# Prologue of the two-batch front end: ordering the second layernorm's output against the first batch's transposes

A Trainium2 kernel in raw Bass, reviewed for correctness before it was run.

## The reference

~~~python
import numpy as np
import jax
import jax.numpy as jnp
def _softmax(x, axis=-1):
    return jax.nn.softmax(x, axis=axis)
def _gelu(x):
    return jax.nn.gelu(x, approximate=True)
def _silu(x):
    return jax.nn.silu(x)
def _sigmoid(x):
    return jax.nn.sigmoid(x)
def _layernorm(x, axis=-1, eps=1e-05):
    m = jnp.mean(x, axis=axis, keepdims=True)
    v = jnp.var(x, axis=axis, keepdims=True)
    return (x - m) / jnp.sqrt(v + eps)
def _scatter_add(tgt, idx, src, axis=0):
    return tgt.at[idx].add(src)
def _segment_sum(src, seg, n):
    return jax.ops.segment_sum(src, seg, n)
kernel_name = 'mk_lm_tower_d1_tok_ids1024_r4_d7b0c0'
def setup_inputs(seed: int=0):
    np.random.seed(seed)
    _w = jnp.asarray
    def _rec_inputs():
        import jax
        import jax.numpy as jnp
        _rk = jax.random.key(seed)
        x = jax.random.randint(jax.random.fold_in(_rk, 1), (16, 128), 0, 249989, jnp.int32)
        return x
    x = _rec_inputs()
    def _L0_tok_setup():
        import jax, jax.numpy as jnp
        import numpy as np
        N_CLASSES = 62500
        IN_FEATURES = 256
        CUTOFFS = [0, 2500, 15000, 47500, N_CLASSES]
        TAIL_HSZ = [64, 64, 16]
        def _adaptive_input(tokens, head_emb, head_w, tail_embs, tail_lins):
            shape = tokens.shape
            flat = tokens.reshape(-1)
            idx0 = jnp.clip(flat, 0, CUTOFFS[1] - 1)
            out = jnp.einsum('nh,dh->nd', head_emb[idx0], head_w)
            mask0 = flat < CUTOFFS[1]
            out = jnp.where(mask0[:, None], out, 0.0)
            for i, (emb, lin) in enumerate(zip(tail_embs, tail_lins)):
                low, high = (CUTOFFS[i + 1], CUTOFFS[i + 2])
                idx = jnp.clip(flat - low, 0, high - low - 1)
                proj = jnp.einsum('nh,hd->nd', emb[idx], lin)
                mask = (flat >= low) & (flat < high)
                out = jnp.where(mask[:, None], proj, out)
            return out.reshape(*shape, IN_FEATURES)
        key = jax.random.key(seed)
        ks = jax.random.split(key, 10)
        tokens = jax.random.randint(ks[0], (8, 1024), 0, N_CLASSES)
        s = 0.02
        head_emb = jax.random.normal(ks[1], (CUTOFFS[1], IN_FEATURES), jnp.float32) * s
        head_w = jax.random.normal(ks[2], (IN_FEATURES, IN_FEATURES), jnp.float32) * s
        tail_emb0 = jax.random.normal(ks[3], (CUTOFFS[2] - CUTOFFS[1], TAIL_HSZ[0]), jnp.float32) * s
        tail_lin0 = jax.random.normal(ks[4], (TAIL_HSZ[0], IN_FEATURES), jnp.float32) * s
        tail_emb1 = jax.random.normal(ks[5], (CUTOFFS[3] - CUTOFFS[2], TAIL_HSZ[1]), jnp.float32) * s
        tail_lin1 = jax.random.normal(ks[6], (TAIL_HSZ[1], IN_FEATURES), jnp.float32) * s
        tail_emb2 = jax.random.normal(ks[7], (CUTOFFS[4] - CUTOFFS[3], TAIL_HSZ[2]), jnp.float32) * s
        tail_lin2 = jax.random.normal(ks[8], (TAIL_HSZ[2], IN_FEATURES), jnp.float32) * s
        return {'tokens': tokens, 'head_emb': head_emb, 'head_w': head_w, 'tail_emb0': tail_emb0, 'tail_lin0': tail_lin0, 'tail_emb1': tail_emb1, 'tail_lin1': tail_lin1, 'tail_emb2': tail_emb2, 'tail_lin2': tail_lin2}
    _L0_tok_all = _L0_tok_setup()
    _L0_tok_in = {k: v for k, v in _L0_tok_all.items() if k in ('head_emb', 'head_w', 'tail_emb0', 'tail_lin0', 'tail_emb1', 'tail_lin1', 'tail_emb2', 'tail_lin2')}
    del _L0_tok_all
    def _L0_attn_setup():
        import math
        import jax, jax.numpy as jnp
        import numpy as np
        B, L, D_MODEL, N_HEADS = (4, 1024, 256, 16)
        HEAD_DIM = D_MODEL // N_HEADS
        NUM_LANDMARKS = 128
        def _split_heads(t):
            b, l, _ = t.shape
            return t.reshape(b, l, N_HEADS, HEAD_DIM).transpose(0, 2, 1, 3)
        def _iterative_inv(mat, n_iter=6):
            I = jnp.eye(mat.shape[-1], dtype=mat.dtype)
            K = mat
            V = K.swapaxes(-1, -2) / jnp.max(jnp.sum(K, axis=-2))
            for _ in range(n_iter):
                KV = jnp.matmul(K, V)
                V = jnp.matmul(0.25 * V, 13.0 * I - jnp.matmul(KV, 15.0 * I - jnp.matmul(KV, 7.0 * I - KV)))
            return V
        key = jax.random.key(seed)
        ks = jax.random.split(key, 7)
        s = 1.0 / math.sqrt(D_MODEL)
        return {'x': jax.random.normal(ks[0], (B, L, D_MODEL), dtype=jnp.float32), 'Wq': jax.random.uniform(ks[1], (D_MODEL, D_MODEL), jnp.float32, -s, s), 'bq': jax.random.uniform(ks[2], (D_MODEL,), jnp.float32, -s, s), 'Wk': jax.random.uniform(ks[3], (D_MODEL, D_MODEL), jnp.float32, -s, s), 'bk': jax.random.uniform(ks[4], (D_MODEL,), jnp.float32, -s, s), 'Wv': jax.random.uniform(ks[5], (D_MODEL, D_MODEL), jnp.float32, -s, s), 'bv': jax.random.uniform(ks[6], (D_MODEL,), jnp.float32, -s, s)}
    _L0_attn_all = _L0_attn_setup()
    _L0_attn_in = {k: v for k, v in _L0_attn_all.items() if k in ('Wq', 'bq', 'Wk', 'bk', 'Wv', 'bv')}
    del _L0_attn_all
    def _L0_ffn_setup():
        import jax, jax.numpy as jnp
        import numpy as np
        B, S, D_MODEL, D_HIDDEN = (4, 512, 256, 1024)
        def act_quant(x):
            scale = 127.0 / jnp.clip(jnp.max(jnp.abs(x), axis=-1, keepdims=True), 1e-05)
            return jnp.clip(jnp.round(x * scale), -128, 127) / scale
        def weight_quant(w):
            scale = 1.0 / jnp.clip(jnp.mean(jnp.abs(w)), 1e-05)
            return jnp.clip(jnp.round(w * scale), -1, 1) / scale
        def bit_linear(x, w):
            xq = x + jax.lax.stop_gradient(act_quant(x) - x)
            wq = w + jax.lax.stop_gradient(weight_quant(w) - w)
            return jnp.einsum('bsd,hd->bsh', xq, wq)
        def depthwise_conv1d(x_bcl, w, b):
            y = jax.lax.conv_general_dilated(x_bcl, w, window_strides=(1,), padding=[(1, 1)], dimension_numbers=('NCH', 'OIH', 'NCH'), feature_group_count=x_bcl.shape[1])
            return y + b[None, :, None]
        key = jax.random.key(seed)
        ks = jax.random.split(key, 5)
        lim1 = 1.0 / np.sqrt(D_MODEL)
        lim2 = 1.0 / np.sqrt(D_HIDDEN)
        limc = 1.0 / np.sqrt(3.0)
        return {'x': jax.random.normal(ks[0], (B, S, D_MODEL), dtype=jnp.float32), 'w1': jax.random.uniform(ks[1], (D_HIDDEN, D_MODEL), jnp.float32, -lim1, lim1), 'conv_w': jax.random.uniform(ks[2], (D_HIDDEN, 1, 3), jnp.float32, -limc, limc), 'conv_b': jax.random.uniform(ks[3], (D_HIDDEN,), jnp.float32, -limc, limc), 'w2': jax.random.uniform(ks[4], (D_MODEL, D_HIDDEN), jnp.float32, -lim2, lim2)}
    _L0_ffn_all = _L0_ffn_setup()
    _L0_ffn_in = {k: v for k, v in _L0_ffn_all.items() if k in ('w1', 'conv_w', 'conv_b', 'w2')}
    del _L0_ffn_all
    return {'x': x, 'L0_tok_head_emb': _L0_tok_in['head_emb'], 'L0_tok_head_w': _L0_tok_in['head_w'], 'L0_tok_tail_emb0': _L0_tok_in['tail_emb0'], 'L0_tok_tail_lin0': _L0_tok_in['tail_lin0'], 'L0_tok_tail_emb1': _L0_tok_in['tail_emb1'], 'L0_tok_tail_lin1': _L0_tok_in['tail_lin1'], 'L0_tok_tail_emb2': _L0_tok_in['tail_emb2'], 'L0_tok_tail_lin2': _L0_tok_in['tail_lin2'], 'L0_attn_Wq': _L0_attn_in['Wq'], 'L0_attn_bq': _L0_attn_in['bq'], 'L0_attn_Wk': _L0_attn_in['Wk'], 'L0_attn_bk': _L0_attn_in['bk'], 'L0_attn_Wv': _L0_attn_in['Wv'], 'L0_attn_bv': _L0_attn_in['bv'], 'L0_ffn_w1': _L0_ffn_in['w1'], 'L0_ffn_conv_w': _L0_ffn_in['conv_w'], 'L0_ffn_conv_b': _L0_ffn_in['conv_b'], 'L0_ffn_w2': _L0_ffn_in['w2']}
def reference(x, L0_tok_head_emb, L0_tok_head_w, L0_tok_tail_emb0, L0_tok_tail_lin0, L0_tok_tail_emb1, L0_tok_tail_lin1, L0_tok_tail_emb2, L0_tok_tail_lin2, L0_attn_Wq, L0_attn_bq, L0_attn_Wk, L0_attn_bk, L0_attn_Wv, L0_attn_bv, L0_ffn_w1, L0_ffn_conv_w, L0_ffn_conv_b, L0_ffn_w2):
    import jax
    import jax.numpy as jnp
    def _L0_tok_ref(tokens, head_emb, head_w, tail_emb0, tail_lin0, tail_emb1, tail_lin1, tail_emb2, tail_lin2):
        import jax, jax.numpy as jnp
        import numpy as np
        N_CLASSES = 62500
        IN_FEATURES = 256
        CUTOFFS = [0, 2500, 15000, 47500, N_CLASSES]
        TAIL_HSZ = [64, 64, 16]
        def _adaptive_input(tokens, head_emb, head_w, tail_embs, tail_lins):
            shape = tokens.shape
            flat = tokens.reshape(-1)
            idx0 = jnp.clip(flat, 0, CUTOFFS[1] - 1)
            out = jnp.einsum('nh,dh->nd', head_emb[idx0], head_w)
            mask0 = flat < CUTOFFS[1]
            out = jnp.where(mask0[:, None], out, 0.0)
            for i, (emb, lin) in enumerate(zip(tail_embs, tail_lins)):
                low, high = (CUTOFFS[i + 1], CUTOFFS[i + 2])
                idx = jnp.clip(flat - low, 0, high - low - 1)
                proj = jnp.einsum('nh,hd->nd', emb[idx], lin)
                mask = (flat >= low) & (flat < high)
                out = jnp.where(mask[:, None], proj, out)
            return out.reshape(*shape, IN_FEATURES)
        return _adaptive_input(tokens, head_emb, head_w, (tail_emb0, tail_emb1, tail_emb2), (tail_lin0, tail_lin1, tail_lin2))
    def _L0_attn_ref(x, Wq, bq, Wk, bk, Wv, bv):
        import math
        import jax, jax.numpy as jnp
        import numpy as np
        B, L, D_MODEL, N_HEADS = (4, 1024, 256, 16)
        HEAD_DIM = D_MODEL // N_HEADS
        NUM_LANDMARKS = 128
        def _split_heads(t):
            b, l, _ = t.shape
            return t.reshape(b, l, N_HEADS, HEAD_DIM).transpose(0, 2, 1, 3)
        def _iterative_inv(mat, n_iter=6):
            I = jnp.eye(mat.shape[-1], dtype=mat.dtype)
            K = mat
            V = K.swapaxes(-1, -2) / jnp.max(jnp.sum(K, axis=-2))
            for _ in range(n_iter):
                KV = jnp.matmul(K, V)
                V = jnp.matmul(0.25 * V, 13.0 * I - jnp.matmul(KV, 15.0 * I - jnp.matmul(KV, 7.0 * I - KV)))
            return V
        Q = _split_heads(x @ Wq.T + bq)
        K = _split_heads(x @ Wk.T + bk)
        V = _split_heads(x @ Wv.T + bv)
        b, h, l, d = Q.shape
        scale = 1.0 / math.sqrt(math.sqrt(HEAD_DIM))
        Q = Q * scale
        K = K * scale
        seg = l // NUM_LANDMARKS
        Q_lm = Q.reshape(b, h, NUM_LANDMARKS, seg, d).mean(axis=-2)
        K_lm = K.reshape(b, h, NUM_LANDMARKS, seg, d).mean(axis=-2)
        kernel_1 = jax.nn.softmax(jnp.einsum('bhld,bhmd->bhlm', Q, K_lm), axis=-1)
        kernel_2 = jax.nn.softmax(jnp.einsum('bhmd,bhnd->bhmn', Q_lm, K_lm), axis=-1)
        kernel_3 = jax.nn.softmax(jnp.einsum('bhmd,bhld->bhml', Q_lm, K), axis=-1)
        X = jnp.matmul(jnp.matmul(kernel_1, _iterative_inv(kernel_2)), jnp.matmul(kernel_3, V))
        out = X.transpose(0, 2, 1, 3).reshape(b, l, h * d)
        return out
    def _L0_ffn_ref(x, w1, conv_w, conv_b, w2):
        import jax, jax.numpy as jnp
        import numpy as np
        B, S, D_MODEL, D_HIDDEN = (4, 512, 256, 1024)
        def act_quant(x):
            scale = 127.0 / jnp.clip(jnp.max(jnp.abs(x), axis=-1, keepdims=True), 1e-05)
            return jnp.clip(jnp.round(x * scale), -128, 127) / scale
        def weight_quant(w):
            scale = 1.0 / jnp.clip(jnp.mean(jnp.abs(w)), 1e-05)
            return jnp.clip(jnp.round(w * scale), -1, 1) / scale
        def bit_linear(x, w):
            xq = x + jax.lax.stop_gradient(act_quant(x) - x)
            wq = w + jax.lax.stop_gradient(weight_quant(w) - w)
            return jnp.einsum('bsd,hd->bsh', xq, wq)
        def depthwise_conv1d(x_bcl, w, b):
            y = jax.lax.conv_general_dilated(x_bcl, w, window_strides=(1,), padding=[(1, 1)], dimension_numbers=('NCH', 'OIH', 'NCH'), feature_group_count=x_bcl.shape[1])
            return y + b[None, :, None]
        h = bit_linear(x, w1)
        h = depthwise_conv1d(h.transpose(0, 2, 1), conv_w, conv_b)
        h = h.transpose(0, 2, 1)
        h = jax.nn.silu(h)
        return bit_linear(h, w2)
    h = _L0_tok_ref(x, L0_tok_head_emb, L0_tok_head_w, L0_tok_tail_emb0, L0_tok_tail_lin0, L0_tok_tail_emb1, L0_tok_tail_lin1, L0_tok_tail_emb2, L0_tok_tail_lin2)
    h = h + _L0_attn_ref(_layernorm(h, axis=-1), L0_attn_Wq, L0_attn_bq, L0_attn_Wk, L0_attn_bk, L0_attn_Wv, L0_attn_bv)
    h = h + _L0_ffn_ref(_layernorm(h, axis=-1), L0_ffn_w1, L0_ffn_conv_w, L0_ffn_conv_b, L0_ffn_w2)
    return h
_drawn_inputs = setup_inputs
def setup_inputs(seed=0):
    import zlib
    import numpy as np
    out = dict(_drawn_inputs(seed))
    spreads = {}
    factors = {'L0_attn_Wq': 4.572, 'L0_attn_bq': 4.839, 'L0_attn_Wk': 3.934, 'L0_attn_bk': 8.0}
    for name, (base, spread) in spreads.items():
        noise = np.random.default_rng([zlib.crc32(name.encode()), seed]).standard_normal(out[name].shape)
        drawn = base * np.exp(spread * noise) if base else spread * noise
        out[name] = jnp.asarray(drawn.astype(out[name].dtype))
    for name, factor in factors.items():
        out[name] = (out[name] * factor).astype(out[name].dtype)
    return out
~~~

## The kernel before

This version failed with a data race:

~~~text
RaceCondition: Single-core race (core 0)
WRITE(space) without proper synchronization with prior op READ(space) which is PE instruction #53, but this WRITE is only synchronized with PE instructions through #52.
Prior Instruction I-304 :  PE Matmult wait:S[xhat_ready]>=1 out=[dt.float32@one2_set:[[512, 128], [1, 128]]] in=[dt.float32@ident_set:[[128, 128], [1, 128]], dt.float32@space_set+3728:[[10176, 128], [1, 128]]] start_tensor_calc=True stop_tensor_calc=True is_transpose=True tile_size=(128, 128) tile_position=(0, 0) 
Current Instruction I-2245 : DVE TensorScalarPtr wait:S[ln_steps]>=22 out=[dt.float32@space_set+3728:[[10176, 128], [1, 256]]] in=[dt.float32@pair1_set:[[1024, 128], [1, 256]], dt.float32@mv_set:[[2, 128], [1, 1]], dt.float32@rstd_set+3:[[4, 128], [1, 1]]] op0=AluOpType.subtract reverse0=False op1=AluOpType.mult reverse1=False apply_transpose=False is_tensor_scalar_addr=False is_scalar_tensor_tensor=False is_tensor_tensor_scan=False negate_second_output=False  update:S[xhat_ready]++1
~~~

Parts that the change does not touch are left out, as marked.

~~~python
from contextlib import ExitStack
import concourse.bass as bass
from concourse import mybir
ALU = mybir.AluOpType
ACT = mybir.ActivationFunctionType
AX = mybir.AxisListType
F32 = mybir.dt.float32
BF16 = mybir.dt.bfloat16
I32 = mybir.dt.int32
NB = 16
L = 128
D = 256
KC = D // 128
NH = 16
HD = D // NH
NG = 4
GH = NH // NG
GW = GH * L
SV = L + HD
SW = L + 2 * HD
HID = 1024
HC = HID // 128
CUTS = [0, 2500, 15000, 47500, 62500]
WIDTHS = [256, 64, 64, 16]
COLS = [0, 256, 320, 384, 400]
EC = [128, 128, 128, 16]
NITER = 6
WARM = 36
LN_EPS = 1e-5
RSQRT_BITS = float(0x5F3759DF - 0x80000000)
FAR = float(1 << 24)
MAGIC = 1.5 * 2.0 ** 23
def lm_tower(nc, tok, head_emb, tail_emb0, tail_emb1, tail_emb2, wcat, wq, wk, wv, bq, bk, bv,
             w1, w2, conv_w, conv_b, out):
    tables = [head_emb, tail_emb0, tail_emb1, tail_emb2]
    with ExitStack() as ctx:
        def sb(name, shape, dt=F32):
            return ctx.enter_context(nc.sbuf_tensor(name, shape, dt))
        def sem(name):
            return ctx.enter_context(nc.semaphore(name))
# ... lines 41 to 93 left out
        S = buf1[:, :].rearrange("p (j i l) -> p j i l", j=NG, i=GH)
        E = S
# ... lines 96 to 98 left out
        Q = buf2[:, 0:NG * GW].rearrange("p (j i l) -> p j i l", j=NG, i=GH)
# ... lines 100 to 109 left out
        W = carve("B", [128, NG, GH, L])
# ... lines 111 to 131 left out
        bank = [ctx.enter_context(nc.psum_tensor(f"bank{k}", [128, 512], F32)) for k in range(4)]
        pair1 = ctx.enter_context(nc.psum_tensor("pair1", [128, 2, 512], F32))
        one1 = ctx.enter_context(nc.psum_tensor("one1", [128, 512], F32))
        one2 = ctx.enter_context(nc.psum_tensor("one2", [128, 512], F32))
        def emb_of(n):
            return buf2[:, 0:COLS[-1]] if isinstance(n, int) and n == 1 else emb
        def front_of(n):
            return pair1[:, 0, :] if isinstance(n, int) and n == 1 else one2
        tok_loaded = sem("tok_loaded")
        wa_loaded = sem("wa_loaded")
# ... lines 142 to 161 left out
        xhat_ready = sem("xhat_ready")
        xT_ready = sem("xT_ready")
        xT_copied = sem("xT_copied")
        qk_ready = sem("qk_ready")
# ... lines 166 to 215 left out
        h_dram = nc.dram_tensor("h_dram", (NB, L, D), F32, kind="Internal").ap()
# ... lines 217 to 224 left out
        N_WA, N_WB = 2, 6
        IT = NITER - 1
# ... lines 227 to 264 left out
        def _(pool):
            def prepare(b):
                pool.wait_ge(embT_ready, 1 if isinstance(b, int) else b)
                nc.gpsimd.tensor_copy(idx_now[:, :], idx_all[:, bass.ds(b, 1), :].rearrange("p a t -> p (a t)")).then_inc(pool_steps, 1)
                nc.gpsimd.memset(emb[:, :], 0.0).then_inc(pool_steps, 1)
                pool.wait_ge(pool_steps, 2 * b)
            def gather(b):
                dst, loaded = emb_of(b), emb1_loaded if isinstance(b, int) and b == 1 else emb_loaded
                idx = idx_all[:, b, :] if isinstance(b, int) and b < 2 else idx_now[:, :]
                for t in range(4):
                    nc.gpsimd.indirect_dma_start(
# ... lines 276 to 296 left out
            def body(b, more=True):
# ... lines 298 to 302 left out
                if more:
                    gather(b + 3)
                if not (isinstance(b, int) and b == NB - 1):
                    divide(b + 1, 0)
            with pool.Fori(0, NB - 2) as b:
# ... lines 308 to 312 left out
        def _(pe):
            def front_embT(n):
                front, emb = front_of(n), emb_of(n)
                if isinstance(n, int) and n == 1:
                    pe.wait_ge(emb1_loaded, 64)
                elif isinstance(n, int) and n == 0:
                    pe.wait_ge(emb_loaded, 64)
                else:
                    pe.wait_ge(emb_loaded, 64 * n)
                if not (isinstance(n, int) and n < 2):
                    pe.wait_ge(v_copied, n)
                for c in range(4):
# ... lines 325 to 332 left out
            def front_xT(n):
                front = front_of(n)
                pe.wait_ge(xhat_ready, n + 1)
                for c in range(KC):
                    mm = pe.transpose(front[:, c * L:(c + 1) * L], xhat[:, c * 128:(c + 1) * 128], ident[:, :])
                mm.then_inc(xT_ready, 1)
            def front_qk(n):
                front = front_of(n)
# ... lines 341 to 353 left out
            def scores(n, t, groups=range(NG)):
                if t == 0 and groups[0] == 0:
                    pe.wait_ge(qk_copied, n + 1)
                    if not (isinstance(n, int) and n == 0):
                        pe.wait_ge(exp_ready, NG * n)
                for j in groups:
# ... lines 360 to 371 left out
            def gram(b, par, j):
# ... lines 373 to 375 left out
                elif j == 3:
                    pe.wait_ge(gy_copied_v, 2 * b + 1)
                elif not (isinstance(b, int) and b == 0):
                    pe.wait_ge(gy_copied_v, 2 * b)
                for i in range(GH):
# ... lines 381 to 401 left out
            def body(b, par, ahead=True):
                n = b + 2
                last = isinstance(b, int) and b == NB - 1
                transpose_s(b, 0)
                if not last:
# ... lines 407 to 437 left out
            def q_step(b, it, g):
                if it == 0:
                    pe.wait_ge(e0_ready, NG * b + g + 1)
                    if not (isinstance(b, int) and b == 0):
                        pe.wait_ge(e6_copied, NG * (b - 1) + g + 1)
                else:
# ... lines 444 to 489 left out
            def weight_sum(k):
                pe.wait_ge(wq_steps, 5 * k + 1)
                pe.matmul(one2[:, k:k + 1], ones[:, :], wsum[:, k:k + 1], start=True, stop=True).then_inc(wsum_ready, 1)
            def batch(b, ff=True):
                f = b - 1
                for it in range(NITER):
                    for g in range(NG):
                        q_step(b, it, g)
                        if ff and it == 0:
                            ey_step(f, g)
                        if ff and (it, g) == (2, 3):
                            ff_inputs(f)
                        if not ff and it in (2, 4) and g == 3:
                            weight_sum(it // 2 - 1)
                    for g in range(NG):
                        p_step(b, it, g)
                        if ff and it == 0:
                            ey_step(f, NG + g)
                        if ff and (it, g) == (2, 0):
                            ff_hidden(f)
                        if ff and (it, g) == (4, 1):
                            ff_max(f)
                        if ff and (it, g) == (4, 3):
                            ff_rows(f)
                        if ff and (it, g) == (5, 3):
                            ff_out(f)
            batch(0, ff=False)
            with pe.Fori(1, NB) as b:
                batch(b)
            for k in range(2 * NG):
                ey_step(NB - 1, k)
            ff_inputs(NB - 1)
            ff_hidden(NB - 1)
            ff_max(NB - 1)
            ff_rows(NB - 1)
            ff_out(NB - 1)
        @block.scalar
        def _(sc):
            def embT_copy(n):
                front = front_of(n)
                sc.wait_ge(embT_ready, n + 1)
                sc.activation(embT[:, 0:3, :], front[:, 0:3 * L].rearrange("p (c l) -> p c l", c=3), ACT.Copy)
                sc.activation(embT[0:16, 3, :], front[0:16, 3 * L:4 * L], ACT.Copy).then_inc(embT_copied, 1)
            def xT_copy(n):
                front = front_of(n)
                sc.wait_ge(xT_ready, n + 1)
                sc.activation(xT[:, :, :], front[:, 0:KC * L].rearrange("p (c l) -> p c l", c=KC), ACT.Copy).then_inc(xT_copied, 1)
            def exps(b, j):
                sc.wait_ge(max_ready, NG * b + j + 1)
                for i in range(GH):
                    ins = sc.activation(S[:, j, i, :], bank[j][:, i * L:(i + 1) * L], ACT.Exp, bias=nmax[:, j, i:i + 1],
                                        accum_out=rsum[:, j, i:i + 1])
                ins.then_inc(exp_ready, 1)
            def st_copy(b, j):
                sc.wait_ge(st_ready, NG * b + j + 1)
                sc.activation(stv[:, j, :, HD:HD + L], one1[:, :].rearrange("p (i l) -> p i l", i=GH), ACT.Copy).then_inc(st_copied, 1)
            def gy_copy_a(b, par, j):
                sc.wait_ge(gy_ready, NG * b + j + 1)
                g, ys = gy_views(b, par, j)
                sc.activation(g[0], g[1], ACT.Copy)
                for y in ys:
                    ins = sc.activation(y[0], y[1], ACT.Copy)
                ins.then_inc(gy_copied_a, 1)
            embT_copy(0)
            embT_copy(1)
            xT_copy(0)
            xT_copy(1)
            exps(0, 0)
            exps(0, 1)
            exps(0, 2)
            def body(b, par, ahead=True):
                n = b + 2
                last = isinstance(b, int) and b == NB - 1
                if last:
                    exps(b, 3)
                st_copy(b, 0)
                if not last:
                    exps(b, 3)
                st_copy(b, 1)
                if ahead:
                    embT_copy(n)
                    st_copy(b, 2)
                    gy_copy_a(b, par, 0)
                    gy_copy_a(b, par, 1)
                    st_copy(b, 3)
                    xT_copy(n)
                    exps(b + 1, 0)
                    exps(b + 1, 1)
                    exps(b + 1, 2)
                elif not last:
                    gy_copy_a(b, par, 0)
                    exps(b + 1, 0)
                    st_copy(b, 2)
                    gy_copy_a(b, par, 1)
                    exps(b + 1, 1)
                    st_copy(b, 3)
                    exps(b + 1, 2)
                else:
                    gy_copy_a(b, par, 0)
                    st_copy(b, 2)
                    gy_copy_a(b, par, 1)
                    st_copy(b, 3)
            with sc.Fori(0, NB - 2, 2) as b:
                body(b, 0)
                body(b + 1, 1)
            body(NB - 2, 0, ahead=False)
            body(NB - 1, 1, ahead=False)
            sc.wait_ge(e0_ready, 1)
            sc.activation(warm[:, :], ninvc[:, :], ACT.Silu)
            def q_copy(b, it, g):
                sc.wait_ge(q_ready, NG * (NITER * b + it) + g + 1)
                sc.activation(Q[:, g, :, :], bank[g][:, :].rearrange("p (i l) -> p i l", i=GH), ACT.Copy).then_inc(q_copied, 1)
            def e_copy(b, it, g):
                sc.wait_ge(e_ready, NG * (IT * b + it) + g + 1)
                sc.activation(E[:, g, :, :], bank[g][:, :].rearrange("p (i l) -> p i l", i=GH), ACT.Copy, scale=0.25).then_inc(e_copied, 1)
            def e6_copy(b, g):
                sc.wait_ge(e6_ready, NG * b + g + 1)
                sc.activation(E6[:, g, :, :], bank[g][:, :].rearrange("p (i l) -> p i l", i=GH), ACT.Copy, scale=0.25).then_inc(e6_copied, 1)
            def ff_inputs(f):
                sc.wait_ge(aT_ready, f + 1)
                sc.activation(aT[:, :, :], one2[:, 0:KC * L // 2].bitcast(BF16).rearrange("p (c l) -> p c l", c=KC), ACT.Copy).then_inc(aT_copied, 1)
                sc.wait_ge(g1_ready, f + 1)
                sc.activation(rowsc[:, 0, :], one1[:, 256:256 + L], ACT.Copy).then_inc(g1_copied, 1)
            def ff_silu(f, half):
                sc.wait_ge(conv_ready, 2 * f + half + 1)
                a = act[:, 4 * half:4 * half + 4, :]
                ins = sc.activation(a, a, ACT.Silu)
                if half == 1:
                    ins.then_inc(silu_ready, 1)
            def ff_rows(f):
                sc.wait_ge(s2row_ready, f + 1)
                sc.activation(rowsc[:, 1, :], one2[:, 128:128 + L], ACT.Copy).then_inc(s2row_copied, 1)
            def batch(b, ff=True):
                f = b - 1
                for it in range(NITER):
                    for g in range(NG):
                        q_copy(b, it, g)
                        if ff and it == 4 and g < 2:
                            ff_silu(f, g)
                    if ff and it == 2:
                        ff_inputs(f)
                    for g in range(NG):
                        if it < IT:
                            e_copy(b, it, g)
                        else:
                            e6_copy(b, g)
                    if ff and it == 4:
                        ff_rows(f)
            batch(0, ff=False)
            with sc.Fori(1, NB) as b:
                batch(b)
            ff_inputs(NB - 1)
            ff_silu(NB - 1, 0)
            ff_silu(NB - 1, 1)
            ff_rows(NB - 1)
        @block.vector
        def _(dve):
            dve.wait_ge(tok_loaded, 16)
            dve.tensor_copy(tok_f[:, :], tok_i[:, :]).then_inc(idx_steps, 1)
            dve.wait_ge(idx_steps, 1)
            dve.tensor_scalar(rel_f[:, 0, :], tok_f[:, :], 0.0, None, ALU.max)
            for t in range(1, 4):
                ins = dve.tensor_scalar(rel_f[:, t, :], tok_f[:, :], float(-CUTS[t]), None, ALU.add)
            ins.then_inc(idx_steps, 1)
            dve.wait_ge(idx_steps, 2)
            dve.tensor_scalar(neg_f[:, :, :], rel_f[:, :, :], 0.0, FAR, ALU.is_lt, ALU.mult).then_inc(idx_steps, 1)
            dve.tensor_scalar(rel_f[:, :, :], rel_f[:, :, :], 0.0, FAR, ALU.max, ALU.min).then_inc(idx_steps, 1)
            dve.wait_ge(idx_steps, 4)
            dve.memset(idx_all[:, NB, :], int(FAR))
            dve.tensor_tensor(idx_all[:, 0:NB, :].rearrange("p b t -> p t b"), rel_f[:, :, :], neg_f[:, :, :], ALU.max).then_inc(idx_ready, 1)
            dve.wait_ge(ident_ready, 1)
            dve.tensor_reduce(parity[:, 0:1], ident[:, :].rearrange("p (g a d) -> p a g d", a=2, d=HD)[:, 0], AX.XY, ALU.add)
            dve.tensor_reduce(parity[:, 1:2], ident[:, :].rearrange("p (g a d) -> p a g d", a=2, d=HD)[:, 1], AX.XY, ALU.add).then_inc(const_steps, 1)
            dve.tensor_copy(ident_b[:, :], ident[:, :]).then_inc(const_steps, 1)
            dve.wait_ge(const_steps, 3)
            dve.tensor_scalar(parity[:, :], parity[:, :], 0.25, None, ALU.mult).then_inc(parity_ready, 1)
            dve.wait_ge(parity_ready, 1)
            LS = 11
            def rsqrt(var, r, steps, base):
                def then(ins, k):
                    ins.then_inc(steps, 1)
                    dve.wait_ge(steps, base + k)
                v, half, t, y = (r[:, k:k + 1] for k in range(4))
                then(dve.tensor_scalar(v, var, LN_EPS, None, ALU.add), 1)
                dve.tensor_scalar(half, v, 0.5, None, ALU.mult).then_inc(steps, 1)
                then(dve.tensor_scalar(y.bitcast(I32), v.bitcast(I32), -0.5, RSQRT_BITS, ALU.mult, ALU.add), 3)
                for k in range(3):
                    then(dve.tensor_scalar(t, y, y, half, ALU.mult, ALU.mult), 4 + 2 * k)
                    then(dve.tensor_scalar(y, t, 1.5, y, ALU.subtract, ALU.mult), 5 + 2 * k)
            def layernorm(n):
                front = front_of(n)
                dve.wait_ge(h_ready, n + 1)
                if not (isinstance(n, int) and n == 0):
                    dve.wait_ge(h_stored, 16 * n)
                dve.bn_stats(stats[:, :], front[:, 0:D]).then_inc(ln_steps, 1)
                dve.wait_ge(ln_steps, LS * n + 1)
                dve.tensor_copy(h_row[:, :], front[:, 0:D]).then_inc(h_copied, 1)
                dve.bn_aggr(mv[:, :], stats[:, :]).then_inc(ln_steps, 1)
                dve.wait_ge(ln_steps, LS * n + 2)
                rsqrt(mv[:, 1:2], rstd, ln_steps, LS * n + 2)
                dve.tensor_scalar(xhat[:, :], front[:, 0:D], mv[:, 0:1], rstd[:, 3:4], ALU.subtract, ALU.mult).then_inc(xhat_ready, 1)
            def qk_copy(n):
                front = front_of(n)
                dve.wait_ge(qk_ready, n + 1)
                if not (isinstance(n, int) and n == 0):
                    dve.wait_ge(scores_ready, NG * n)
                for t in range(KC):
                    dve.tensor_scalar(qT[:, t, :], front[:, t * L:(t + 1) * L], bq_sb[:, t:t + 1], None, ALU.add)
                for t in range(KC):
                    o = (KC + t) * L
                    ins = dve.scalar_tensor_tensor(
                        out=kT[:, t, :, :], in0=front[:, o:o + L].unsqueeze(1).to_broadcast([128, 2, L]), scalar=bk_sb[:, t:t + 1],
                        in1=parity[:, :].unsqueeze(2).to_broadcast([128, 2, L]), op0=ALU.add, op1=ALU.mult)
                ins.then_inc(qk_copied, 1)
            def v_copy(n, par):
                o = par * (HD + L)
                dve.wait_ge(v_ready, n + 1)
                if not (isinstance(n, int) and n < 2):
                    dve.wait_ge(gy_ready, NG * (n - 1))
                for t in range(KC):
                    src = one2[:, t * 128:(t + 1) * 128].rearrange("p (j a d) -> p j a d", j=NG, a=2)
                    bias = bv_sb[:, t * 128:(t + 1) * 128].rearrange("p (j a d) -> p j a d", j=NG, a=2)
                    ins = dve.tensor_tensor(stv[:, :, 2 * t:2 * t + 2, o:o + HD], src, bias, ALU.add)
                ins.then_inc(v_copied, 1)
            def rowmax(b, j):
                dve.wait_ge(scores_ready, NG * b + j + 1)
                dve.tensor_reduce(nmax[:, j, :], bank[j][:, :].rearrange("p (i l) -> p i l", i=GH), AX.X, ALU.max, negate=True).then_inc(max_ready, 1)
            def recip(b, j):
                dve.wait_ge(exp_ready, NG * b + j + 1)
                dve.reciprocal(rinv[:, j, :], rsum[:, j, :]).then_inc(rinv_ready, 1)
            def colsum(b, j):
                dve.wait_ge(st_copied, NG * b + j + 1)
                dve.tensor_reduce(colsums[:, bass.ds(b * NG + j, 1), :].rearrange("p a i -> p (a i)"), stv[:, j, :, HD:HD + L], AX.X, ALU.add).then_inc(colsum_ready, 1)
            def gy_copy_v(b, par, j):
                dve.wait_ge(gy_ready, NG * b + j + 1)
                g, ys = gy_views(b, par, j)
                dve.tensor_copy(g[0], g[1])
                for y in ys:
                    ins = dve.tensor_copy(y[0], y[1])
                ins.then_inc(gy_copied_v, 1)
            layernorm(0)
            layernorm(1)
            dve.wait_ge(wb_loaded, 16 * N_WB)
            qk_copy(0)
            v_copy(0, 0)
            for j in range(NG):
                rowmax(0, j)
            recip(0, 0)
            qk_copy(1)
            recip(0, 1)
            def body(b, par, ahead=True):
                n = b + 2
                last = isinstance(b, int) and b == NB - 1
                recip(b, 2)
                if not last:
                    v_copy(b + 1, 1 - par)
                if not last:
                    colsum(b, 0)
                recip(b, 3)
                if last:
                    colsum(b, 0)
                if not ahead and not last:
                    for j in range(NG):
                        rowmax(b + 1, j)
                colsum(b, 1)
                if ahead:
                    layernorm(n)
                if not ahead and not last:
                    recip(b + 1, 0)
                colsum(b, 2)
                if ahead:
                    for j in range(NG):
                        rowmax(b + 1, j)
                    recip(b + 1, 0)
                gy_copy_v(b, par, 2)
                if not last:
                    recip(b + 1, 1)
                if ahead:
                    qk_copy(n)
                if last:
                    return
                gy_copy_v(b, par, 3)
                colsum(b, 3)
            with dve.Fori(0, NB - 2, 2) as b:
                body(b, 0)
                body(b + 1, 1)
            body(NB - 2, 0, ahead=False)
            body(NB - 1, 1, ahead=False)
            colsum(NB - 1, 3)
            dve.wait_ge(colsum_ready, NB * NG)
            dve.tensor_reduce(cmax[:, 0:1], colsums[:, :, :], AX.XY, ALU.max).then_inc(c_steps, 1)
            dve.wait_ge(c_steps, 1)
            dve.tensor_copy(cmax[:, 1:2], cmax[:, 0:1]).then_inc(c_steps, 1)
            dve.wait_ge(ct_ready, 1)
            dve.tensor_reduce(cone[0:1, 0:1], one2[0:1, 0:128], AX.X, ALU.max).then_inc(c_steps, 1)
            dve.wait_ge(c_steps, 3)
            dve.reciprocal(cone[0:1, 1:2], cone[0:1, 0:1]).then_inc(c_steps, 1)
            dve.wait_ge(c_steps, 4)
            dve.tensor_scalar(cone[0:1, 2:3], cone[0:1, 1:2], -1.0, None, ALU.mult).then_inc(c_steps, 1)
            dve.wait_ge(cb_ready, 1)
            dve.tensor_copy(ninvc[:, :], one2[:, 128:129]).then_inc(c_steps, 1)
            dve.wait_ge(c_steps, 6)
            def e0(b, g):
                if isinstance(b, int) and b == 0:
                    dve.wait_ge(st_ready, NB * NG)
                else:
                    dve.wait_ge(q_ready, NG * (NITER * (b - 1) + IT) + g + 1)
                dve.scalar_tensor_tensor(
                    out=E[:, g, :, :], in0=G_all[:, bass.ds(b * NG + g, 1), :].rearrange("p o (i l) -> p (o i) l", i=GH),
                    scalar=ninvc[:, 0:1], in1=ident[:, :].unsqueeze(1).to_broadcast([128, GH, L]),
                    op0=ALU.mult, op1=ALU.add).then_inc(e0_ready, 1)
            for g in range(NG):
                e0(0, g)
            gy_copy_v(NB - 1, 1, 3)
            def weight_abs(k):
                dve.wait_ge((w1_loaded, w2_loaded)[k], 16)
                dve.tensor_reduce(wsum[:, k:k + 1], w_f, AX.X, ALU.add, apply_absolute_value=True).then_inc(wq_steps, 1)
            def weight_quant(k):
                dst = (w1_q, w2_q)[k].rearrange("p c n -> p (c n)")
                dve.wait_ge(wsum_ready, k + 1)
                dve.tensor_scalar(wmean[:, k:k + 1], one2[:, k:k + 1], 1.0 / (D * HID), 1e-5, ALU.mult, ALU.max).then_inc(wq_steps, 1)
                dve.wait_ge(wq_steps, 5 * k + 2)
                dve.reciprocal(wscale[:, k:k + 1], wmean[:, k:k + 1]).then_inc(wq_steps, 1)
                dve.wait_ge(wq_steps, 5 * k + 3)
                dve.tensor_scalar(w_f, w_f, wscale[:, k:k + 1], 1.0, ALU.mult, ALU.min).then_inc(wq_steps, 1)
                dve.wait_ge(wq_steps, 5 * k + 4)
                dve.tensor_scalar(w_f, w_f, -1.0, MAGIC, ALU.max, ALU.add).then_inc(wq_steps, 1)
                dve.wait_ge(wq_steps, 5 * k + 5)
                dve.tensor_scalar(dst, w_f, MAGIC, None, ALU.subtract).then_inc(w_quantized, 1)
            def w_step(b, it, g):
                dve.wait_ge(q_copied, NG * (NITER * b + it) + g + 1)
                if it > 0:
                    dve.wait_ge(e_ready, NG * (IT * b + it - 1) + g + 1)
                elif not (isinstance(b, int) and b == 0):
                    dve.wait_ge(e6_ready, NG * (b - 1) + g + 1)
                dve.scalar_tensor_tensor(out=W[:, g, :, :], in0=E[:, g, :, :], scalar=3.0, in1=Q[:, g, :, :],
                                         op0=ALU.mult, op1=ALU.add).then_inc(w_ready, 1)
            def attention_out(b):
                dve.wait_ge(h_loaded, 16 * (b + 1))
                if not (isinstance(b, int) and b == 0):
                    dve.wait_ge(y_copied, b)
                dve.tensor_tensor(h2[:, :], h_in[:, :], Y_all[:, bass.ds(b * D, D)], ALU.add).then_inc(res_steps, 1)
                dve.wait_ge(ey_ready, b + 1)
                dve.wait_ge(res_steps, b + 1)
                dve.tensor_tensor(h2[:, :], h2[:, :], one1[:, 0:D], ALU.subtract).then_inc(h2_ready, 1)
            FS = 29
            def step(ins):
                ins.then_inc(f_steps, 1)
            def done(f, k):
                dve.wait_ge(f_steps, FS * f + k)
            def ff_stats(f):
                dve.wait_ge(h2_ready, f + 1)
                step(dve.bn_stats(stats2[:, :], h2[:, :]))
                done(f, 1)
                dve.memset(hid[:, :, 0:1], 0.0)
                dve.memset(hid[:, :, L + 1:L + 2], 0.0)
                step(dve.bn_aggr(mv2[:, :], stats2[:, :]))
            def ff_norm(f):
                done(f, 2)
                rsqrt(mv2[:, 1:2], rstd2, f_steps, FS * f + 2)
                step(dve.tensor_scalar(xh2[:, :], h2[:, :], mv2[:, 0:1], rstd2[:, 3:4], ALU.subtract, ALU.mult))
            def ff_scale(f, k, first):
                step(dve.tensor_scalar(aclip[:, k:k + 1], amax[:, k:k + 1], 1e-5, None, ALU.max))
                done(f, first)
                step(dve.reciprocal(ainv[:, k:k + 1], aclip[:, k:k + 1]))
                step(dve.tensor_scalar(adeq[:, k:k + 1], aclip[:, k:k + 1], 1.0 / 127.0, wmean[:, k:k + 1], ALU.mult, ALU.mult))
                done(f, first + 2)
                step(dve.tensor_scalar(ascale[:, k:k + 1], ainv[:, k:k + 1], 127.0, None, ALU.mult))
                done(f, first + 3)
            def ff_absmax(f):
                done(f, 12)
                step(dve.tensor_reduce(amax[:, 0:1], xh2[:, :], AX.X, ALU.max, apply_absolute_value=True))
                done(f, 13)
                ff_scale(f, 0, 14)
            def ff_round(f):
                step(dve.tensor_scalar(xh2[:, :], xh2[:, :], ascale[:, 0:1], 127.0, ALU.mult, ALU.min))
                done(f, 18)
                step(dve.tensor_scalar(xh2[:, :], xh2[:, :], -128.0, MAGIC, ALU.max, ALU.add))
                dve.tensor_scalar(diag[:, 0, :], ident[:, :], adeq[:, 0:1], None, ALU.mult)
                done(f, 19)
                dve.tensor_scalar(a_q[:, :], xh2[:, :], MAGIC, None, ALU.subtract).then_inc(a_ready, 1)
            def ff_dequant(f, half):
                if half == 0:
                    dve.wait_ge(hid_ready, f + 1)
                    dve.wait_ge(g1_copied, f + 1)
                step(dve.tensor_tensor(hid[:, 4 * half:4 * half + 4, 1:L + 1], pair1[:, half, :].rearrange("p (c l) -> p c l", c=4),
                                       rowsc[:, 0, :].unsqueeze(1).to_broadcast([128, 4, L]), ALU.mult))
            def ff_conv(f, k, half):
                if k == 0 and isinstance(f, int):
                    dve.wait_ge(cw_loaded, 32)
                if half == 0:
                    done(f, 21 + k)
                for c in range(4 * half, 4 * half + 4):
                    if k == 0:
                        ins = dve.tensor_scalar(act[:, c, :], hid[:, c, 1:L + 1], cw_sb[:, c, 1:2], cb_sb[:, c:c + 1], ALU.mult, ALU.add)
                    else:
                        o = 0 if k == 1 else 2
                        ins = dve.scalar_tensor_tensor(out=act[:, c, :], in0=hid[:, c, o:o + L], scalar=cw_sb[:, c, o:o + 1],
                                                       in1=act[:, c, :], op0=ALU.mult, op1=ALU.add)
                if k == 2:
                    ins.then_inc(conv_ready, 1)
# ... lines 891 to 911 left out
            def ff_out(f):
                dve.wait_ge(y_ready, f + 1)
                if isinstance(f, int) and f == NB - 1:
                    dve.wait_ge(y_stored, 16 * f)
                else:
# ... lines 917 to 983 left out
def kernel(x, L0_tok_head_emb, L0_tok_head_w, L0_tok_tail_emb0, L0_tok_tail_lin0, L0_tok_tail_emb1, L0_tok_tail_lin1,
# ... lines 985 to 1002 left out
    for name, v in arrays.items():
        v = np.ascontiguousarray(v)
        sent[f"in_{name}"] = v
        args.append(nc.dram_tensor(f"in_{name}", v.shape, mybir.dt.from_np(v.dtype), kind="ExternalInput").ap())
    args.append(nc.dram_tensor("out_0", (NB, L, D), F32, kind="ExternalOutput").ap())
# ... lines 1008 to 1011 left out
~~~

## The change

The tower starts batches 0 and 1 early by giving batch 1 its own embedding buffer (`buf2`) and its own PSUM front (`pair1[:, 0, :]`), so both layernorms run back to back on the vector engine before any Q/K work. Both still share one `xhat` tile. The revision makes the second layernorm wait on `xT_ready` before it overwrites `xhat`, so the first batch's two PE transposes have read it. In later trips the vector engine already passes `qk_copy(n - 1)` before `layernorm(n)`, so the wait is emitted only for `n == 1`.

~~~diff
--- before.py
+++ after.py
@@ -686,8 +686,10 @@
                 dve.tensor_copy(h_row[:, :], front[:, 0:D]).then_inc(h_copied, 1)
                 dve.bn_aggr(mv[:, :], stats[:, :]).then_inc(ln_steps, 1)
                 dve.wait_ge(ln_steps, LS * n + 2)
                 rsqrt(mv[:, 1:2], rstd, ln_steps, LS * n + 2)
+                if isinstance(n, int) and n == 1:
+                    dve.wait_ge(xT_ready, 1)
                 dve.tensor_scalar(xhat[:, :], front[:, 0:D], mv[:, 0:1], rstd[:, 3:4], ALU.subtract, ALU.mult).then_inc(xhat_ready, 1)
             def qk_copy(n):
                 front = front_of(n)
                 dve.wait_ge(qk_ready, n + 1)
~~~

## The check

The check is the build for the chip, then a run in the instruction-level simulator with its race detector on. The run must end, and the outputs must be finite and agree with the reference within bounds. The ways it can end:

A. it passes
B. a data race: two accesses to the same memory (SBUF, PSUM or DRAM) that nothing orders, a PSUM bank conflict among them
C. a semaphore race: a wait that different increments can meet, or an increment or clear that is not ordered with a wait and can change what the wait sees
D. deadlock or hang: instructions wait on each other for ever, whether the build finds the cycle, the simulator stops, or the run times out
E. NaN or inf turns up in an output or on the way
F. wrong values: finite, but they differ from the reference by more than the check allows
G. a read of memory that was never written or still holds another tile's data, or an access out of bounds
H. the build refuses the kernel: no space, an operand or instruction that the hardware rules do not allow, or a check of the builder such as low-precision accumulation
I. the chip stops the program with an error

## The review, before the run

**The reported race.** `layernorm(1)` writes `xhat` while PE #53, the `c = 0` transpose of `front_xT(0)`, may still read it. The vector engine's latest news from PE was `h_ready >= 2`, which covers PE through #52. The count fits: 36 warm-up matmuls, then plausibly 4 transposes and 4 projections for each of two batches, makes 52.

The new `dve.wait_ge(xT_ready, 1)` is met by `mm.then_inc(xT_ready, 1)`. That increment sits on the last transpose (`c = 1`, PE #54). The Trainium skill's TensorE page says matmuls start and complete in program order, so the wait covers both reads. Closed.

**Deadlock from the new wait.** `front_xT(0)` waits only on `xhat_ready >= 1`, which `layernorm(0)` gives. The old report lists that transpose as a prior access, so PE can reach it before the second `xhat` write. Everything PE did before it is covered by `h_ready >= 2`, already awaited. ACT's `xT_copy(0)` is not on this path. `xT_copy(1)` needs `xT_ready >= 2`, then `xhat_ready >= 2`, then `xT_ready >= 1`: a chain with no cycle.

**Trace-time condition.** `isinstance(n, int) and n == 1` fires once, in the prologue call. Loop calls pass a register expression. For `n >= 2`, `qk_copy(n - 1)` waited on `qk_ready >= n`. That follows `front_xT(n - 1)` through its copied `xT`, so PE's reads of `xhat` are done.

**Semaphore.** `xT_ready` rises by one per batch, from PE only. A second waiter does not consume it, and no visible line clears it.

**LN temporaries.** `LS = 11`: two stat steps plus nine in `rsqrt`. The last wait is `11 + 2 + 9 = 22`, matching the report. `stats`, `mv`, `rstd` and `h_row` for `n = 1` were all written before the old failing instruction and raised nothing. `h_row` is guarded by `h_stored >= 16`.

**PSUM.** The tiles use 4 + 2 + 1 + 1 = 8 banks. `front_xT(0)` writes `one2` after `layernorm(0)` has read it. `front_xT(1)` writes `pair1[:, 0, :]` only after `xhat_ready >= 2`, which follows the vector engine's reads of that front.

**qT and kT.** `qk_copy(1)` waits on `scores_ready >= 4`, so all of `scores(0)` has read them.

**emb.** `front_embT(2)` waits on `emb_loaded >= 128`, right because batch 1 counts on `emb1_loaded`. It also waits on `v_copied >= 2`, so `one2` is free of `v_copy(1)`.

**Least trusted: later reuse in the same prologue.** The old run stopped at the first race, so two places went untested.

- `xT_copy(1)` overwrites `xT`. That is ordered after batch 0's Q/K and V matmuls only if PE issues both before `front_xT(1)`. The PE prologue is not shown. The steady loop keeps this order, with V of `b + 1` early and `xT` of `b + 2` later.
- The first `gram(0, 0, 0)` appears to write `pair1` with no wait for it at `b == 0`, while `qk_copy(1)` reads `pair1[:, 0, :]`. The chain `recip(0, 0)`, divide, transpose, `st_copy(0, 0)` does not cover that read, because `qk_copy(1)` comes after `recip(0, 0)`. Cover can come from PE's V step for `b + 1`. That step has to wait for `qk_copied >= b + 2` before reusing `one2` in every later trip, and it is traced with a register index, so trip 0 gets the same wait. It most likely stands right after `transpose_s(b, 0)`, since `v_copy(b + 1, ...)` comes near the head of the vector body.

**Numerics.** The wait changes no value. The layernorm, rounding and inverse arithmetic is untouched.

Chances: A 0.75, B 0.14, C 0.01, D 0.03, E 0.01, F 0.04, G 0.01, H 0.005, I 0.005.

Forecast: A

## The result

The version passed the check.

## Why

The change closes the one race that the earlier run reported, and it adds no cycle of waits.

**`xhat`.** The report fixes the trip. The write reads `pair1_set`, which is `front_of(1)`, and waits for `ln_steps >= 22`. With `LS = 11`, batch 1 starts at 11, adds two statistics steps and nine in `rsqrt`, and reaches 22. The read waits for `xhat_ready >= 1` and writes `one2_set`, so it belongs to `front_xT(0)`. It starts at offset 3728, where the write also starts, so it is the `c = 0` transpose.

Before the change the vector engine knew of PE only through #52, and nothing held `layernorm(1)` until the transposes had read `xhat`. Now `dve.wait_ge(xT_ready, 1)` stands directly before the write. Its increment, `mm.then_inc(xT_ready, 1)`, follows the `c` loop and is on the last transpose. The TensorE page of the Trainium skill says that matmuls complete in program order, so that increment covers both reads.

**Later batches.** The wait is traced only for `n == 1`. For `n = 2` and up, the vector engine has passed `dve.wait_ge(qk_ready, n + 1)` in `qk_copy` of the batch before. For `layernorm(2)` that is the prologue's `qk_copy(1)`, which needs `qk_ready >= 2`. Q and K of a batch are computed after its `xhat` has been transposed.

**No deadlock.** In code order the waiter is the new wait in `layernorm(1)`, and the `xhat_ready` increment follows it. `front_xT(0)` waits only for `xhat_ready >= 1`, which `layernorm(0)` gave earlier. The PE work before it, through #52, is covered by the `h_ready >= 2` that the vector engine has already passed, so `xT_ready` reaches 1 without anything that stands after the new wait.

**Slips that would have broken it (not run).**
- A threshold of 2 would hang. The second `xT_ready` increment comes from `front_xT(1)`, which waits for `xhat_ready >= 2`, and that increment stands after the wait.
- An increment on the `c = 0` transpose would leave the read of `xhat[:, 128:256]` unordered.
- The wait placed after the `tensor_scalar` would leave the reported race as it was.

**Other shared places.**
- `qT` and `kT`: `qk_copy(1)` waits for `scores_ready >= 4`, all four groups of batch 0.
- `emb` and `one2`: `front_embT(2)` waits for `emb_loaded >= 128`, so the new rows are in `emb`, and for `v_copied >= 2`, so `one2` is free.
- `h_row`: `layernorm(n)` waits for `h_stored >= 16 * n`.

**What the evidence does not settle.** The two runs differ by this wait alone: the first stopped at the race and the second passed. The first run could not vouch for anything after its stop; the pass does, as far as the simulator and its detector see. The pass shows that the detector found nothing in the reuse of `xT` and of `pair1[:, 0, :]`, but the PE lines that order those accesses are left out above, so their exact chain stays unnamed. What the wait costs in time is not shown.

## On a chip

The pass leaves timing and engine arithmetic on a chip open. The Trainium skill's "ScalarE: Activation LUTs" page gives measured `exp` errors of up to 165 ULP, and `ACT.Exp` feeds the softmax and then six inverse iterations. Nothing shown says how closely the simulator models that.

## The review in hindsight

The forecast was right. The step that decided it was reading the position of `mm.then_inc(xT_ready, 1)`: it is on the last transpose, so one wait covers both reads of `xhat`. The next step showed that `front_xT(0)` waits only for `xhat_ready >= 1` and that PE's earlier work was already awaited, so the new wait cannot close a cycle.

The check of `n >= 2` mattered as much. It showed why a wait traced only in the prologue is enough, by finding the `qk_ready` wait that the vector engine has already passed.

The two doubts about `xT_copy(1)` and the first write into `pair1` were fair. The first run had stopped too early to test them, and the PE lines that answer them are left out above. For `pair1` the review inferred a wait from what later trips must need and said "most likely" of its place. The pass agrees with that inference but does not show the line. No real flaw stands out.

## What to carry to other kernels

When two prologue batches share a buffer that the loop reuses safely, look for the wait which protects the loop and ask whether the prologue has passed it yet. For a wait added against a race, check that its increment covers every reader, as one on the last reader does where all readers are on one engine that completes in order. Check too that neither the readers nor what their engine runs before them needs anything produced after the wait. A race report stops at the first fault, so the buffers reused after that point have to be traced afresh.
